# A change to a kernel

A Trainium2 kernel in raw Bass for eight cores. Each change is traced through the code before it is run; then its result is given, and at the end why.

## The inputs

From the reference program:

~~~python
kernel_name = 'mk_seq_preln_d1_jaxref_2048_0aeabf'
def setup_inputs(seed: int = 0):
    np.random.seed(seed)
    _w = jnp.asarray
    def _L0_attn_setup():
        import jax, jax.numpy as jnp
        import numpy as np
        D_MODEL = 2048
        NUM_HEADS = 16
        HEAD_DIM = D_MODEL // NUM_HEADS
        key = jax.random.key(seed)
        ks = jax.random.split(key, 6)
        B, T = (4, 2048)
        x = jax.random.normal(ks[0], (B, T, D_MODEL), dtype=jnp.float32)
        s = 1.0 / np.sqrt(D_MODEL)
        Wq = jax.random.normal(ks[1], (D_MODEL, D_MODEL), dtype=jnp.float32) * s
        Wk = jax.random.normal(ks[2], (D_MODEL, D_MODEL), dtype=jnp.float32) * s
        Wv = jax.random.normal(ks[3], (D_MODEL, D_MODEL), dtype=jnp.float32) * s
        Wo = jax.random.normal(ks[4], (D_MODEL, D_MODEL), dtype=jnp.float32) * s
        bo = jax.random.normal(ks[5], (D_MODEL,), dtype=jnp.float32) * 0.01
        return {'x': x, 'Wq': Wq, 'Wk': Wk, 'Wv': Wv, 'Wo': Wo, 'bo': bo}
    _L0_attn_in = _L0_attn_setup()
    def _L0_ffn_setup():
        import jax, jax.numpy as jnp
        import numpy as np
        B, S, H, I, E, TOP_K, NS = (2, 2048, 2048, 1408, 8, 2, 2)
        SI = I * NS
        INIT = 0.02
        key = jax.random.key(seed)
        ks = jax.random.split(key, 9)
        f32 = jnp.float32
        return {'hidden_states': jax.random.normal(ks[0], (B, S, H), f32), 'router_w': jax.random.normal(ks[1], (E, H), f32) * INIT, 'gate_w': jax.random.normal(ks[2], (E, H, I), f32) * INIT, 'up_w': jax.random.normal(ks[3], (E, H, I), f32) * INIT, 'down_w': jax.random.normal(ks[4], (E, I, H), f32) * INIT, 's_gate_w': jax.random.normal(ks[5], (H, SI), f32) * INIT, 's_gate_b': jnp.zeros((SI,), f32), 's_up_w': jax.random.normal(ks[6], (H, SI), f32) * INIT, 's_up_b': jnp.zeros((SI,), f32), 's_down_w': jax.random.normal(ks[7], (SI, H), f32) * INIT, 's_down_b': jnp.zeros((H,), f32)}
    _L0_ffn_in = _L0_ffn_setup()
    _d = {
        "L0_attn_x": _L0_attn_in["x"],
        "L0_attn_Wq": _L0_attn_in["Wq"],
        "L0_attn_Wk": _L0_attn_in["Wk"],
        "L0_attn_Wv": _L0_attn_in["Wv"],
        "L0_attn_Wo": _L0_attn_in["Wo"],
        "L0_attn_bo": _L0_attn_in["bo"],
        "L0_ffn_router_w": _L0_ffn_in["router_w"],
        "L0_ffn_gate_w": _L0_ffn_in["gate_w"],
        "L0_ffn_up_w": _L0_ffn_in["up_w"],
        "L0_ffn_down_w": _L0_ffn_in["down_w"],
        "L0_ffn_s_gate_w": _L0_ffn_in["s_gate_w"],
        "L0_ffn_s_gate_b": _L0_ffn_in["s_gate_b"],
        "L0_ffn_s_up_w": _L0_ffn_in["s_up_w"],
        "L0_ffn_s_up_b": _L0_ffn_in["s_up_b"],
        "L0_ffn_s_down_w": _L0_ffn_in["s_down_w"],
        "L0_ffn_s_down_b": _L0_ffn_in["s_down_b"],
    }
    _x0 = _d["L0_attn_x"]
    _d["L0_attn_x"] = jax.random.normal(jax.random.fold_in(jax.random.key(seed), 1), (2, 8192, 2048), dtype=_x0.dtype)
    del _x0
    return _d
~~~

## The kernel

This version passes the check below. Parts that the changes do not touch are left out, as marked.

~~~python
import numpy as np
from contextlib import ExitStack
import concourse.bass as bass
import concourse.mybir as mybir
from concourse.bass_utils import run_bass_kernel_spmd
F32 = mybir.dt.float32
BF16 = mybir.dt.bfloat16
AF = mybir.ActivationFunctionType
ALU = mybir.AluOpType
AX = mybir.AxisListType.X
B, T, D = 2, 8192, 2048
NE, II, SI = 8, 1408, 2816
NI = II // 128
NSI = SI // 128
ND = D // 128
EPS = 1e-5
ISC = float(1.0 / np.sqrt(128.0))
TCORE = 2048
TH = 1024
NG = 16
NX, NL, NS = 8, 5, 12
NU = (NE + 2) * NI
NDN = (NE + 2) * 16
NWD = NE + 2
def up_index(hf, e, i):
    return hf * NU + e * NI + i
def down_index(hf, e, ut, k):
    return hf * NDN + e * 16 + ut * 2 + k
def build():
    nc = bass.Bass("TRN2", target_bir_lowering=False)
    def din(name, shape):
        return nc.dram_tensor(name, shape, F32, kind="ExternalInput").ap()
# ... lines 33 to 51 left out
    out = nc.dram_tensor("out", [TCORE, D], F32, kind="ExternalOutput").ap()
    qT_d = nc.dram_tensor("qT_d", [512, T], BF16, kind="Internal").ap()
    kT_d = nc.dram_tensor("kT_d", [512, T], BF16, kind="Internal").ap()
    v_d = nc.dram_tensor("v_d", [4, 128, T], BF16, kind="Internal").ap()
    scr1_d = nc.dram_tensor("scr1_d", [128, ND * TH], BF16, kind="Internal").ap()
    top = ExitStack()
    def sem(name):
        return top.enter_context(nc.semaphore("s_" + name))
    def sems(name, n):
        return [sem(f"{name}{i}") for i in range(n)]
    s_const, s_rw, s_wqkv, s_ones = sem("const"), sem("rw"), sem("wqkv"), sem("ones")
    s_xin = sems("xin", NX)
    s_nm, s_sd, s_ln = sem("nm"), sem("sd"), sem("ln")
    s_tr, s_lnT, s_mm, s_qkv = sem("tr"), sem("lnT"), sem("mm"), sem("qkv")
    s_st = sems("st", NS)
    s_qld, s_kld, s_vld = sem("qld"), sem("kld"), sem("vld")
    s_sc, s_ex, s_pv, s_lnd, s_rec = sem("sc"), sem("ex"), sem("pv"), sem("lnd"), sem("rec")
    s_ctx, s_ctr, s_scr, s_spill = sem("ctx"), sem("ctr"), sem("scr"), sem("spill")
    s_wo = sems("wo", ND)
    s_bo, s_rl = sem("bo"), sem("rl")
    s_res = sems("res", 8)
    s_op, s_oadd = sem("op"), sem("oadd")
    s_nm2, s_sd2, s_ln2 = sem("nm2"), sem("sd2"), sem("ln2")
    s_tr2, s_ln2T, s_lg, s_lgc, s_sel = sem("tr2"), sem("ln2T"), sem("lg"), sem("lgc"), sem("sel")
    s_e1, s_comb, s_ptr, s_cmbT = sem("e1"), sem("comb"), sem("ptr"), sem("cmbT")
    s_crow, s_cbm, s_cb = sem("crow"), sem("cbm"), sem("cb")
    s_gld, s_uld = sems("gld", 2), sems("uld", 2)
    s_dld = sems("dld", NI)
    s_gmm, s_umm, s_act, s_t2 = sem("gmm"), sem("umm"), sem("act"), sem("t2")
    s_dmm, s_dadd, s_sdb = sem("dmm"), sem("dadd"), sem("sdb")
    s_out = sem("out")
    s_vf, s_af = sem("vf"), sem("af")
    def sb(es, name, shape, dt=F32):
        return es.enter_context(nc.sbuf_tensor(name, shape, dt))
    def ps(es, name, shape, dt=F32):
        return es.enter_context(nc.psum_tensor(name, shape, dt))
    identb = sb(top, "identb", [128, 128], BF16)
    identf_sb = sb(top, "identf_sb", [128, 128])
    onesb = sb(top, "onesb", [128, 128], BF16)
    onesf_sb = sb(top, "onesf_sb", [1, 128])
    sgb_sb = sb(top, "sgb_sb", [128, NSI])
    sub_sb = sb(top, "sub_sb", [128, NSI])
    rwT = sb(top, "rwT", [128, ND * NE], BF16)
    eps_c = sb(top, "eps_c", [128, 1])
    with ExitStack() as es:
        wq_sb = sb(es, "wq_sb", [128, 4 * D], BF16)
        wk_sb = sb(es, "wk_sb", [128, 4 * D], BF16)
        wv_sb = sb(es, "wv_sb", [128, 4 * D], BF16)
        xa = [sb(es, f"xa{i}", [128, D]) for i in range(NX)]
        junk = sb(es, "junk", [128, D])
        lntm = [sb(es, f"lntm{i}", [128, D], BF16) for i in range(NL)]
# ... lines 103 to 105 left out
        st_nm = sb(es, "st_nm", [128, 8])
        st_sq = sb(es, "st_sq", [128, 8])
        st_sd = sb(es, "st_sd", [128, 8])
        st_rs = sb(es, "st_rs", [128, 8])
        p1tr = [ps(es, f"p1tr{i}", [128, 1024], BF16) for i in range(4)]
        p1mm = [ps(es, f"p1mm{i}", [128, 512]) for i in range(2)]
    s1h = [sb(top, f"s1h{i}", [128, D]) for i in range(8)]
    combT = sb(top, "combT", [128, TH])
    with ExitStack() as es:
        scrT = [sb(es, f"scrT{i}", [128, ND * TH], BF16) for i in range(2)]
        with ExitStack() as e2:
            qT = sb(e2, "qT", [128, T], BF16)
            kT = sb(e2, "kT", [128, T], BF16)
            v_tm = sb(e2, "v_tm", [128, T], BF16)
            wT = [sb(e2, f"wT{i}", [128, 1024], BF16) for i in range(2)]
            ctx_sb = [sb(e2, f"ctx{i}", [128, 1024], BF16) for i in range(2)]
            lnD = sb(e2, "lnD", [128, 1024])
            recip = sb(e2, "recip", [128, 1024])
            psS = [ps(e2, f"psS{i}", [128, 1024]) for i in range(2)]
            ps_sums = ps(e2, "ps_sums", [128, 1024])
            ps_ctx = ps(e2, "ps_ctx", [128, 1024])
    vtA = [psS[0][:, 0:64].bitcast(BF16), psS[0][:, 512:576].bitcast(BF16)]
    with ExitStack() as es:
        scr = sb(es, "scr", [128, ND * TH], BF16)
        wo_sb = [sb(es, f"wo{i}", [128, D], BF16) for i in range(ND)]
        bo_sb = sb(es, "bo_sb", [1, D])
        psP = [ps(es, f"psP{i}", [128, D]) for i in range(2)]
    with ExitStack() as es:
        ln2T = sb(es, "ln2T", [128, ND * TH], BF16)
        silu_sb = sb(es, "silu_sb", [128, TH])
        with ExitStack() as e4:
            ln2tm = [sb(e4, f"ln2tm{i}", [128, D], BF16) for i in range(8)]
            junk2 = sb(e4, "junk2", [128, D])
# ... lines 139 to 145 left out
            comb = [sb(e4, f"comb{i}", [128, 8]) for i in range(2)]
            p4tr = [ps(e4, f"p4tr{i}", [128, 1024], BF16) for i in range(4)]
            ps_lg = [ps(e4, f"ps_lg{i}", [128, 512]) for i in range(2)]
            ps_pt = ps(e4, "ps_pt", [128, 512])
        A = sb(es, "A_sb", [128, NI * TH], BF16)
        u7 = sb(es, "u7", [128, TH])
        wd_sb = sb(es, "wd_sb", [128, NI * D], BF16)
        row = sb(es, "row", [1, D])
        cb_sb = sb(es, "cb_sb", [128, TH])
        gw_r = [sb(es, f"gw{i}", [128, D], BF16) for i in range(2)]
        uw_r = [sb(es, f"uw{i}", [128, D], BF16) for i in range(2)]
        psG = [ps(es, f"psG{i}", [128, TH]) for i in range(2)]
        psU = [ps(es, f"psU{i}", [128, TH]) for i in range(2)]
    def out_rows(hf, ut):
        base = 1024 * hf + 512 * (ut // 4) + (ut % 4)
        return slice(base, base + 509, 4)
    def sync_program(sy):
        def load_x(g):
            for k in range(4):
                tt = 4 * g + k
                if tt >= NX:
                    sy.wait_ge(s_ln, tt - NX + 1)
                sy.dma_start(out=xa[tt % NX][:], in_=x[128 * tt:128 * (tt + 1), :]).then_inc(s_xin[tt % NX], 16)
        def store_qkv(g):
            for j in range(12):
                sy.wait_ge(s_qkv, 12 * g + j + 1)
                if j < 8:
                    dst = (qT_d, kT_d)[j // 4]
                    sy.dma_start(out=dst[128 * (j % 4):128 * (j % 4 + 1), 512 * g:512 * (g + 1)],
                                 in_=stage[j][:]).then_inc(s_st[j], 16)
                else:
                    tt = 4 * g + j - 8
                    for hl in range(4):
                        sy.dma_start(out=v_d[hl][:, 128 * tt:128 * (tt + 1)],
                                     in_=stage[j][:, 128 * hl:128 * (hl + 1)]).then_inc(s_st[j], 16)
        load_x(0)
        load_x(1)
        for g in range(NG):
            if g + 2 < NG:
                load_x(g + 2)
            store_qkv(g)
        for j in range(NS):
            sy.wait_ge(s_st[j], (16 if j < 8 else 64) * NG)
        for h in range(4):
            if h > 0:
                sy.wait_ge(s_sc, 512 * h)
            sy.dma_start(out=qT[:], in_=qT_d[128 * h:128 * (h + 1), :]).then_inc(s_qld, 16)
            sy.dma_start(out=kT[:], in_=kT_d[128 * h:128 * (h + 1), :]).then_inc(s_kld, 16)
            if h > 0:
                sy.wait_ge(s_pv, 512 * h)
            sy.dma_start(out=v_tm[:], in_=v_d[h]).then_inc(s_vld, 16)
        sy.wait_ge(s_scr, 256)
        sy.dma_start(out=scr1_d, in_=scrT[1][:]).then_inc(s_spill, 16)
        for hf in range(2):
            if hf == 1:
                sy.wait_ge(s_dadd, NDN)
                sy.wait_ge(s_dmm, NDN)
                sy.dma_start(out=scr[:], in_=scr1_d).then_inc(s_rl, 16)
            sy.dma_start(out=bo_sb[:], in_=bo_row).then_inc(s_bo, 16)
            if hf == 1:
                sy.wait_ge(s_out, 128)
            for ut in range(8):
                sy.dma_start(out=s1h[ut][:], in_=xres[out_rows(hf, ut), :]).then_inc(s_res[ut], 16)
            for e in range(NE):
                if e == 0:
                    sy.wait_ge(s_cmbT, 8 * (hf + 1))
                else:
                    sy.wait_ge(s_cbm, 8 * hf + e)
                sy.dma_start(out=row[0:1, 0:TH], in_=combT[e:e + 1, :]).then_inc(s_crow, 16)
            sy.wait_ge(s_cbm, 8 * (hf + 1))
            sy.dma_start(out=row[:], in_=sdb).then_inc(s_sdb, 16)
        sy.wait_ge(s_out, 256)
    def pool_program(g):
        for dst, src in ((identb, identf), (identf_sb, identf), (onesf_sb, onesf),
                         (sgb_sb, sgb_t), (sub_sb, sub_t)):
            g.dma_start(out=dst[:], in_=src).then_inc(s_const, 16)
        for w_sb, w_in in ((wq_sb, wq), (wk_sb, wk)):
            for oc in range(4):
                g.dma_start(out=w_sb[:, oc * D:(oc + 1) * D].rearrange("p (d c) -> p d c", c=128),
                            in_=w_in[oc]).then_inc(s_wqkv, 16)
        g.dma_start(out=wv_sb[:].rearrange("p (d c) -> p d c", c=512), in_=wv).then_inc(s_wqkv, 16)
        g.dma_start(out=rwT[:], in_=rwt).then_inc(s_rw, 16)
        def load_up(u, src_g, src_u):
            if u >= 2:
                g.wait_ge(s_umm, u - 1)
            g.dma_start(out=gw_r[u % 2][:].rearrange("p (d c) -> p d c", c=128),
                        in_=src_g).then_inc(s_gld[u % 2], 16)
            g.dma_start(out=uw_r[u % 2][:].rearrange("p (d c) -> p d c", c=128),
                        in_=src_u).then_inc(s_uld[u % 2], 16)
        for hf in range(2):
            if hf == 0:
                g.wait_ge(s_scr, 256)
                g.wait_ge(s_spill, 16)
            else:
                g.wait_ge(s_dadd, NDN)
                g.wait_ge(s_dmm, NDN)
            for d in range(ND):
                g.dma_start(out=wo_sb[d][:], in_=wo[d]).then_inc(s_wo[d], 16)
            for e in range(NE):
                for i in range(NI):
                    if i == 0 and e == 0:
                        g.wait_ge(s_cmbT, 8 * (hf + 1))
                    load_up(up_index(hf, e, i), gw[e, i], uw[e, i])
                    if i == 0 and e > 0:
                        g.wait_ge(s_dmm, down_index(hf, e, 0, 0))
                    g.dma_start(out=wd_sb[:, i * D:(i + 1) * D], in_=dw[e, i]).then_inc(s_dld[i], 16)
# ... lines 252 to 257 left out
    def tensor_program(t):
        t.wait_ge(s_const, 80)
        def transposes(g):
            for d in range(ND):
                n = 16 * g + d
                if n >= 4:
                    t.wait_ge(s_lnT, n - 3)
                for k in range(4):
                    tt = 4 * g + k
                    if d == 0:
                        t.wait_ge(s_ln, tt + 1)
                    ins = t.transpose(p1tr[d % 4][:, 128 * k:128 * (k + 1)],
                                      lntm[tt % NL][:, 128 * d:128 * (d + 1)], identb[:])
                ins.then_inc(s_tr, 1)
        def project(g):
            for j in range(12):
                n = 12 * g + j
                if n >= 2:
                    t.wait_ge(s_qkv, n - 1)
                for d in range(ND):
                    if j == 0:
                        t.wait_ge(s_lnT, 16 * g + d + 1)
                    act = lnT[g % 2][:, 512 * d:512 * (d + 1)]
                    if j < 8:
                        w_sb = (wq_sb, wk_sb)[j // 4]
                        lhs = w_sb[:, (j % 4) * D + 128 * d:(j % 4) * D + 128 * (d + 1)]
                        ins = t.matmul(p1mm[n % 2][:], lhs, act, start=(d == 0), stop=(d == ND - 1))
                    else:
                        k = j - 8
                        ins = t.matmul(p1mm[n % 2][:], lnT[g % 2][:, 512 * d + 128 * k:512 * d + 128 * (k + 1)],
                                       wv_sb[:, 512 * d:512 * (d + 1)], start=(d == 0), stop=(d == ND - 1))
                ins.then_inc(s_mm, 1)
        transposes(0)
        t.wait_ge(s_wqkv, 144)
        for g in range(NG):
            project(g)
            if g + 1 < NG:
                transposes(g + 1)
        def ctx_transposes(c):
            t.wait_ge(s_ctx, c + 1)
            t.wait_ge(s_ex, 64 * (c + 1))
            for dl in range(8):
                n = 8 * c + dl
                if n >= 2:
                    t.wait_ge(s_scr, n - 1)
                t.transpose(vtA[dl % 2][:], ctx_sb[c % 2][:, 128 * dl:128 * (dl + 1)], identb[:]).then_inc(s_ctr, 1)
        for h in range(4):
            for qc in range(8):
                c = 8 * h + qc
                if qc > 0:
                    ctx_transposes(c - 1)
                def scores(j):
                    n = 64 * c + j
                    if n >= 2:
                        t.wait_ge(s_ex, n - 1)
                    if j == 0:
                        t.wait_ge(s_scr, 8 * c)
                        if qc == 0:
                            t.wait_ge(s_qld, 16 * (h + 1))
                            t.wait_ge(s_kld, 16 * (h + 1))
                    for n2 in range(2):
                        ins = t.matmul(psS[j % 2][:, 512 * n2:512 * (n2 + 1)], kT[:, 128 * j:128 * (j + 1)],
                                       qT[:, 1024 * qc + 512 * n2:1024 * qc + 512 * (n2 + 1)],
                                       start=True, stop=True)
                    ins.then_inc(s_sc, 1)
                scores(0)
                scores(1)
                for j in range(64):
                    t.wait_ge(s_ex, 64 * c + j + 1)
                    if j == 0:
                        if qc == 0:
                            t.wait_ge(s_vld, 16 * (h + 1))
                        if c > 0:
                            t.wait_ge(s_lnd, c)
                            t.wait_ge(s_ctx, c)
                    for n2 in range(2):
                        t.matmul(ps_sums[:, 512 * n2:512 * (n2 + 1)], onesb[:],
                                 wT[j % 2][:, 512 * n2:512 * (n2 + 1)], start=(j == 0), stop=(j == 63))
                    for n2 in range(2):
                        ins = t.matmul(ps_ctx[:, 512 * n2:512 * (n2 + 1)], v_tm[:, 128 * j:128 * (j + 1)],
                                       wT[j % 2][:, 512 * n2:512 * (n2 + 1)], start=(j == 0), stop=(j == 63))
                    ins.then_inc(s_pv, 1)
                    if j + 2 < 64:
                        scores(j + 2)
            ctx_transposes(8 * h + 7)
        for hf in range(2):
            t.wait_ge(s_bo, 16 * (hf + 1))
            if hf == 0:
                t.wait_ge(s_scr, 256)
                t.wait_ge(s_lnd, 32)
                t.wait_ge(s_ctx, 32)
            else:
                t.wait_ge(s_rl, 16)
                t.wait_ge(s_dadd, NDN)
            for ut in range(8):
                n = 8 * hf + ut
                if ut >= 2:
                    t.wait_ge(s_oadd, n - 1)
                for q in range(4):
                    t.matmul(psP[ut % 2][:, 512 * q:512 * (q + 1)], onesf_sb[:],
                             bo_sb[0:1, 512 * q:512 * (q + 1)], start=True, stop=False)
                for d in range(ND):
                    if ut == 0:
                        t.wait_ge(s_wo[d], 16 * (hf + 1))
                    src = scrT[0] if hf == 0 else scr
                    for q in range(4):
                        ins = t.matmul(psP[ut % 2][:, 512 * q:512 * (q + 1)],
                                       src[:, d * TH + 128 * ut:d * TH + 128 * (ut + 1)],
                                       wo_sb[d][:, 512 * q:512 * (q + 1)], start=False, stop=(d == ND - 1))
                ins.then_inc(s_op, 1)
            t.wait_ge(s_oadd, 8 * (hf + 1))
            if hf == 0:
                t.wait_ge(s_rw, 16)
            for ut in range(8):
                n = 8 * hf + ut
                t.wait_ge(s_ln2, n + 1)
                for d in range(ND):
# ... lines 375 to 377 left out
                    t.transpose(p4tr[m % 4][:, 0:128], ln2tm[ut][:, 128 * d:128 * (d + 1)],
                                identb[:]).then_inc(s_tr2, 1)
                if ut >= 1:
                    t.wait_ge(s_comb, n)
# ... lines 382 to 386 left out
                for d in range(ND):
                    t.wait_ge(s_ln2T, 16 * n + d + 1)
                    ins = t.matmul(ps_lg[ut % 2][:, 0:8], ln2T[:, d * TH + 128 * ut:d * TH + 128 * (ut + 1)],
                                   rwT[:, 8 * d:8 * (d + 1)], start=(d == 0), stop=(d == ND - 1))
                ins.then_inc(s_lg, 1)
# ... lines 392 to 431 left out
            for e in range(NE):
# ... lines 433 to 441 left out
                for i in range(NI):
                    up(up_index(hf, e, i))
                down(e, False)
            for ih in range(2):
                t.wait_ge(s_dadd, down_index(hf, NE + ih, 0, 0))
# ... lines 447 to 451 left out
    def scalar_program(s):
        fences = [0]
        def own(ins):
            fences[0] += 1
            ins.then_inc(s_af, 1)
            s.wait_ge(s_af, fences[0])
        s.wait_ge(s_ones, 1)
        def squares(g):
            p = 4 * (g % 2)
            s.wait_ge(s_nm, g + 1)
            for k in range(4):
                own(s.activation(junk[:], xa[(4 * g + k) % NX][:], AF.Square,
                                 bias=st_nm[:, p + k:p + k + 1], accum_out=st_sq[:, p + k:p + k + 1]))
            for k in range(4):
                ins = s.activation(st_sd[:, p + k:p + k + 1], st_sq[:, p + k:p + k + 1], AF.Sqrt,
                                   scale=1.0 / D, bias=eps_c[:])
            ins.then_inc(s_sd, 1)
        def evacuate(g):
            for j in range(12):
                n = 12 * g + j
                s.wait_ge(s_mm, n + 1)
                if g > 0:
                    s.wait_ge(s_st[j], (16 if j < 8 else 64) * g)
                s.activation(stage[j][:], p1mm[n % 2][:], AF.Copy).then_inc(s_qkv, 1)
        squares(0)
        for g in range(NG):
            if g + 1 < NG:
                squares(g + 1)
            evacuate(g)
        for c in range(32):
            for j in range(64):
                n = 64 * c + j
                s.wait_ge(s_sc, n + 1)
                if n >= 2:
                    s.wait_ge(s_pv, n - 1)
                s.activation(wT[j % 2][:], psS[j % 2][:], AF.Exp, scale=ISC).then_inc(s_ex, 1)
            s.wait_ge(s_pv, 64 * (c + 1))
            s.activation(lnD[:], ps_sums[:], AF.Ln).then_inc(s_lnd, 1)
            s.wait_ge(s_lnd, c + 1)
            if c > 0:
                s.wait_ge(s_ctx, c)
            s.activation(recip[:], lnD[:], AF.Exp, scale=-1.0).then_inc(s_rec, 1)
        for hf in range(2):
            for grp in range(4):
                s.wait_ge(s_nm2, 4 * hf + grp + 1)
                for ut in (2 * grp, 2 * grp + 1):
                    own(s.activation(junk2[:], s1h[ut][:], AF.Square, bias=s2[:, 8 + ut:9 + ut],
                                     accum_out=s2[:, 16 + ut:17 + ut]))
                for ut in (2 * grp, 2 * grp + 1):
                    ins = s.activation(s2[:, 24 + ut:25 + ut], s2[:, 16 + ut:17 + ut], AF.Sqrt,
                                       scale=1.0 / D, bias=eps_c[:])
                ins.then_inc(s_sd2, 1)
            for ut in range(8):
                p = ut % 2
                s.wait_ge(s_sel, 8 * hf + ut + 1)
                s.activation(e1t[p][:], lg[p][:], AF.Exp, bias=cstat[p][:, 1:2]).then_inc(s_e1, 1)
            s.wait_ge(s_cmbT, 8 * (hf + 1))
            for e in range(NE):
# ... lines 510 to 524 left out
    def vector_program(v):
        fences = [0]
        def own(ins):
            fences[0] += 1
            ins.then_inc(s_vf, 1)
            v.wait_ge(s_vf, fences[0])
        v.memset(onesb[:], 1.0)
        v.memset(eps_c[:], EPS).then_inc(s_ones, 1)
        def norm(g):
            p = 4 * (g % 2)
            for k in range(4):
                tt = 4 * g + k
                v.wait_ge(s_xin[tt % NX], 16 * (tt // NX + 1))
            if g >= 2:
                v.wait_ge(s_sd, g - 1)
            for k in range(4):
                ins = v.reduce_sum(st_sr[:, p + k:p + k + 1], xa[(4 * g + k) % NX][:], axis=AX)
            own(ins)
            ins = v.tensor_scalar_mul(st_nm[:, p:p + 4], st_sr[:, p:p + 4], -1.0 / D)
            ins.then_inc(s_nm, 1)
            v.wait_ge(s_sd, g + 1)
            own(v.reciprocal(st_rs[:, p:p + 4], st_sd[:, p:p + 4]))
            for k in range(4):
                tt = 4 * g + k
                if tt >= NL:
                    v.wait_ge(s_tr, 16 * ((tt - NL) // 4 + 1))
                v.tensor_scalar(lntm[tt % NL][:], xa[tt % NX][:], st_nm[:, p + k:p + k + 1],
                                st_rs[:, p + k:p + k + 1], ALU.add, ALU.mult).then_inc(s_ln, 1)
            if g >= 2:
                v.wait_ge(s_mm, 12 * (g - 1))
            for d in range(ND):
                v.wait_ge(s_tr, 16 * g + d + 1)
                v.tensor_copy(lnT[g % 2][:, 512 * d:512 * (d + 1)], p1tr[d % 4][:, 0:512]).then_inc(s_lnT, 1)
        for g in range(NG):
            norm(g)
        def scr_copies(c):
            h, qc = c // 8, c % 8
            for dl in range(8):
                v.wait_ge(s_ctr, 8 * c + dl + 1)
                col = (8 * (qc % 2) + dl) * TH + 512 * (h % 2) + 128 * (qc // 2)
                v.tensor_copy(scrT[h // 2][:, col:col + 128], vtA[dl % 2][:]).then_inc(s_scr, 1)
        for h in range(4):
            for qc in range(8):
                c = 8 * h + qc
                if qc > 0:
                    scr_copies(c - 1)
                v.wait_ge(s_rec, c + 1)
                if c >= 2:
                    v.wait_ge(s_ctr, 8 * (c - 1))
                v.tensor_mul(ctx_sb[c % 2][:], ps_ctx[:], recip[:]).then_inc(s_ctx, 1)
            scr_copies(8 * h + 7)
        for hf in range(2):
            for ut in range(8):
                n = 8 * hf + ut
                v.wait_ge(s_op, n + 1)
                v.wait_ge(s_res[ut], 16 * (hf + 1))
                v.tensor_tensor(s1h[ut][:], s1h[ut][:], psP[ut % 2][:], ALU.add).then_inc(s_oadd, 1)
            v.wait_ge(s_oadd, 8 * (hf + 1))
            for grp in range(4):
                a, b = 2 * grp, 2 * grp + 2
                for ut in (a, a + 1):
                    ins = v.reduce_sum(s2[:, ut:ut + 1], s1h[ut][:], axis=AX)
                own(ins)
                v.tensor_scalar_mul(s2[:, 8 + a:8 + b], s2[:, a:b], -1.0 / D).then_inc(s_nm2, 1)
                v.wait_ge(s_sd2, 4 * hf + grp + 1)
                own(v.reciprocal(s2[:, 32 + a:32 + b], s2[:, 24 + a:24 + b]))
                for ut in (a, a + 1):
                    v.tensor_scalar(ln2tm[ut][:], s1h[ut][:], s2[:, 8 + ut:9 + ut],
                                    s2[:, 32 + ut:33 + ut], ALU.add, ALU.mult).then_inc(s_ln2, 1)
            own(v.memset(pad[:], 0.0))
            for ut in range(8):
                n, p = 8 * hf + ut, ut % 2
                for d in range(ND):
                    m = 16 * n + d
                    v.wait_ge(s_tr2, m + 1)
                    v.tensor_copy(ln2T[:, d * TH + 128 * ut:d * TH + 128 * (ut + 1)],
                                  p4tr[m % 4][:, 0:128]).then_inc(s_ln2T, 1)
                if ut >= 1:
# ... lines 603 to 606 left out
                v.wait_ge(s_lgc, n + 1)
                own(v.max(out=top8[p][:], in_=lg[p][:]))
                v.tensor_scalar_mul(cstat[p][:, 1:2], top8[p][:, 0:1], -1.0)
                own(v.tensor_single_scalar(cstat[p][:, 0:1], top8[p][:, 2:3], top8[p][:, 1:2], ALU.add))
                own(v.tensor_scalar_mul(cstat[p][:, 0:1], cstat[p][:, 0:1], 0.5))
                own(v.tensor_scalar_sub(sel[p][:], lg[p][:], cstat[p][:, 0:1]))
                own(v.tensor_scalar_mul(sel[p][:], sel[p][:], 1e7))
                own(v.tensor_scalar_min(sel[p][:], sel[p][:], 1.0))
                v.tensor_scalar_max(sel[p][:], sel[p][:], 0.0).then_inc(s_sel, 1)
                v.wait_ge(s_sel, n + 1)
# ... lines 617 to 624 left out
            def add_down(e):
                for ut in range(8):
                    pair = psG if ut % 2 == 0 else psU
                    for k in range(2):
                        n = down_index(hf, e, ut, k)
                        v.wait_ge(s_dmm, n + 1)
                        if n % NDN >= 16:
                            v.wait_ge(s_dadd, n - 15)
                        v.tensor_tensor(s1h[ut][:, 1024 * k:1024 * (k + 1)], s1h[ut][:, 1024 * k:1024 * (k + 1)],
                                        pair[k][:], ALU.add).then_inc(s_dadd, 1)
            for e in range(NE):
                c = 8 * hf + e
# ... lines 637 to 640 left out
                for i in range(NI):
# ... lines 642 to 644 left out
                    own(v.tensor_mul(silu_sb[:], silu_sb[:], psU[u % 2][:]))
                    v.tensor_mul(A[:, i * TH:(i + 1) * TH], silu_sb[:], cb_sb[:]).then_inc(s_t2, 1)
                add_down(e)
            for ih in range(2):
                for i in range(NI):
                    u = up_index(hf, NE + ih, i)
                    v.wait_ge(s_act, u + 1)
                    v.tensor_mul(A[:, i * TH:(i + 1) * TH], silu_sb[:], u7[:]).then_inc(s_t2, 1)
                add_down(NE + ih)
    with nc.Block() as blk:
# ... lines 655 to 667 left out
    def restage_w(w):
        noc = w.shape[1] // 128
        return np.ascontiguousarray(w.reshape(ND, 128, noc, 128).transpose(2, 1, 0, 3))
# ... lines 671 to 690 left out
def kernel(**inputs):
    nc = build()
    in_maps = [_restage(inputs, c) for c in range(8)]
    res = run_bass_kernel_spmd(nc, in_maps, core_ids=list(range(8)))
    out = np.empty((B, T, D), np.float32)
    for c in range(8):
        b, qd = c // 4, c % 4
        out[b, TCORE * qd:TCORE * (qd + 1)] = res.results[c]["out"]
    return out
~~~

## The check

Each version is built for the chip and then run in the instruction-level simulator with its race detector on. The run must end, and the outputs must be finite and agree with the reference within bounds. A version can fail by a data race, a semaphore race, a deadlock, NaN or inf, wrong values, a read of memory that it has not written, or a refusal by the build. The simulator fills memory that was never written with NaN and refuses most reads of bytes that still belong to an earlier tile.

## Change 1, to the kernel above

~~~diff
--- before.py
+++ after.py
@@ -22,6 +22,20 @@
 NU = (NE + 2) * NI
 NDN = (NE + 2) * 16
 NWD = NE + 2
+NCH = 64
+GSIZE = (3,) * 20 + (2, 2)
+GBASE = tuple(sum(GSIZE[:i]) for i in range(22))
+NGP = 22
+NW = 6
+POOL_GROUPS = (2, 5, 8, 11, 14, 17)
+DVE_GROUPS = tuple(i for i in range(20) if i not in POOL_GROUPS)
+PV_SLOTS = tuple((() if i < 3 else (i - 3,) if i < 7 else (4, 5) if i == 7 else (i - 2,) if i < 11
+                  else (9, 10) if i == 11 else (i - 1,) if i < 15 else (14, 15) if i == 15 else (i,))
+                 for i in range(22))
+def dve_adds(n):
+    return 13 * (n // NGP) + max(DVE_GROUPS.index(n % NGP), 1)
+def pool_adds(n):
+    return 6 * (n // NGP) + POOL_GROUPS.index(n % NGP) + 1
 def up_index(hf, e, i):
     return hf * NU + e * NI + i
 def down_index(hf, e, ut, k):
@@ -64,8 +78,9 @@
     s_nm, s_sd, s_ln = sem("nm"), sem("sd"), sem("ln")
     s_tr, s_lnT, s_mm, s_qkv = sem("tr"), sem("lnT"), sem("mm"), sem("qkv")
     s_st = sems("st", NS)
-    s_qld, s_kld, s_vld = sem("qld"), sem("kld"), sem("vld")
-    s_sc, s_ex, s_pv, s_lnd, s_rec = sem("sc"), sem("ex"), sem("pv"), sem("lnd"), sem("rec")
+    s_qld, s_kld, s_vld = sems("qld", 4), sems("kld", 2), sems("vld", 2)
+    s_sc, s_ex, s_pv = sem("sc"), sem("ex"), sem("pv")
+    s_vadd, s_padd, s_pred, s_red, s_sum = sem("vadd"), sem("padd"), sem("pred"), sem("red"), sem("sum")
     s_ctx, s_ctr, s_scr, s_spill = sem("ctx"), sem("ctr"), sem("scr"), sem("spill")
     s_wo = sems("wo", ND)
     s_bo, s_rl = sem("bo"), sem("rl")
@@ -80,7 +95,7 @@
     s_gmm, s_umm, s_act, s_t2 = sem("gmm"), sem("umm"), sem("act"), sem("t2")
     s_dmm, s_dadd, s_sdb = sem("dmm"), sem("dadd"), sem("sdb")
     s_out = sem("out")
-    s_vf, s_af = sem("vf"), sem("af")
+    s_vf, s_af, s_gf = sem("vf"), sem("af"), sem("gf")
     def sb(es, name, shape, dt=F32):
         return es.enter_context(nc.sbuf_tensor(name, shape, dt))
     def ps(es, name, shape, dt=F32):
@@ -93,6 +108,7 @@
     sub_sb = sb(top, "sub_sb", [128, NSI])
     rwT = sb(top, "rwT", [128, ND * NE], BF16)
     eps_c = sb(top, "eps_c", [128, 1])
+    ones_sq = sb(top, "ones_sq", [128, 128])
     with ExitStack() as es:
         wq_sb = sb(es, "wq_sb", [128, 4 * D], BF16)
         wk_sb = sb(es, "wk_sb", [128, 4 * D], BF16)
@@ -109,22 +125,24 @@
         st_rs = sb(es, "st_rs", [128, 8])
         p1tr = [ps(es, f"p1tr{i}", [128, 1024], BF16) for i in range(4)]
         p1mm = [ps(es, f"p1mm{i}", [128, 512]) for i in range(2)]
+    with ExitStack() as es:
+        kT = [sb(es, f"kT{i}", [128, T], BF16) for i in range(2)]
+        v_tm = [sb(es, f"v_tm{i}", [128, T], BF16) for i in range(2)]
+        qr = [sb(es, f"qr{i}", [128, 512], BF16) for i in range(4)]
+        scrT = [sb(es, f"scrT{i}", [128, ND * TH], BF16) for i in range(2)]
+        wT = [sb(es, f"wT{i}", [128, 1536], BF16) for i in range(NW)]
+        acc_v = sb(es, "acc_v", [128, 1536])
+        acc_p = sb(es, "acc_p", [128, 1536])
+        red_v = sb(es, "red_v", [128, 512])
+        red_p = sb(es, "red_p", [128, 512])
+        recip = sb(es, "recip", [128, 512])
+        ctx_sb = [sb(es, f"ctx{i}", [128, 512], BF16) for i in range(2)]
+        psS = [ps(es, f"psS{i}", [128, 1536]) for i in range(2)]
+        ps_ctx = ps(es, "ps_ctx", [128, 512])
+        ps_aux = ps(es, "ps_aux", [128, 512])
+    vt = ps_aux[:, 0:256].bitcast(BF16)
     s1h = [sb(top, f"s1h{i}", [128, D]) for i in range(8)]
     combT = sb(top, "combT", [128, TH])
-    with ExitStack() as es:
-        scrT = [sb(es, f"scrT{i}", [128, ND * TH], BF16) for i in range(2)]
-        with ExitStack() as e2:
-            qT = sb(e2, "qT", [128, T], BF16)
-            kT = sb(e2, "kT", [128, T], BF16)
-            v_tm = sb(e2, "v_tm", [128, T], BF16)
-            wT = [sb(e2, f"wT{i}", [128, 1024], BF16) for i in range(2)]
-            ctx_sb = [sb(e2, f"ctx{i}", [128, 1024], BF16) for i in range(2)]
-            lnD = sb(e2, "lnD", [128, 1024])
-            recip = sb(e2, "recip", [128, 1024])
-            psS = [ps(e2, f"psS{i}", [128, 1024]) for i in range(2)]
-            ps_sums = ps(e2, "ps_sums", [128, 1024])
-            ps_ctx = ps(e2, "ps_ctx", [128, 1024])
-    vtA = [psS[0][:, 0:64].bitcast(BF16), psS[0][:, 512:576].bitcast(BF16)]
     with ExitStack() as es:
         scr = sb(es, "scr", [128, ND * TH], BF16)
         wo_sb = [sb(es, f"wo{i}", [128, D], BF16) for i in range(ND)]
@@ -186,15 +204,24 @@
             store_qkv(g)
         for j in range(NS):
             sy.wait_ge(s_st[j], (16 if j < 8 else 64) * NG)
-        for h in range(4):
-            if h > 0:
-                sy.wait_ge(s_sc, 512 * h)
-            sy.dma_start(out=qT[:], in_=qT_d[128 * h:128 * (h + 1), :]).then_inc(s_qld, 16)
-            sy.dma_start(out=kT[:], in_=kT_d[128 * h:128 * (h + 1), :]).then_inc(s_kld, 16)
-            if h > 0:
-                sy.wait_ge(s_pv, 512 * h)
-            sy.dma_start(out=v_tm[:], in_=v_d[h]).then_inc(s_vld, 16)
-        sy.wait_ge(s_scr, 256)
+        def load_kv(h):
+            if h >= 2:
+                sy.wait_ge(s_sc, 16 * NGP * (h - 1))
+            sy.dma_start(out=kT[h % 2][:], in_=kT_d[128 * h:128 * (h + 1), :]).then_inc(s_kld[h % 2], 16)
+            if h >= 2:
+                sy.wait_ge(s_pv, 16 * NGP * (h - 1))
+            sy.dma_start(out=v_tm[h % 2][:], in_=v_d[h]).then_inc(s_vld[h % 2], 16)
+        for c in range(NCH):
+            h, qc = c // 16, c % 16
+            if c >= 4:
+                sy.wait_ge(s_sc, NGP * (c - 3))
+            sy.dma_start(out=qr[c % 4][:], in_=qT_d[128 * h:128 * (h + 1), 512 * qc:512 * (qc + 1)]).then_inc(
+                s_qld[c % 4], 16)
+            if c == 0:
+                load_kv(0)
+            if qc == 4 and h < 3:
+                load_kv(h + 1)
+        sy.wait_ge(s_scr, NCH)
         sy.dma_start(out=scr1_d, in_=scrT[1][:]).then_inc(s_spill, 16)
         for hf in range(2):
             if hf == 1:
@@ -225,6 +252,23 @@
                             in_=w_in[oc]).then_inc(s_wqkv, 16)
         g.dma_start(out=wv_sb[:].rearrange("p (d c) -> p d c", c=512), in_=wv).then_inc(s_wqkv, 16)
         g.dma_start(out=rwT[:], in_=rwt).then_inc(s_rw, 16)
+        def own(ins, n):
+            ins.then_inc(s_gf, 1)
+            g.wait_ge(s_gf, n)
+        for c in range(NCH):
+            for k, grp in enumerate(POOL_GROUPS):
+                n = NGP * c + grp
+                g.wait_ge(s_ex, n + 1)
+                if k == 0:
+                    ins = g.tensor_copy(acc_p[:], wT[n % NW][:])
+                else:
+                    ins = g.tensor_tensor(acc_p[:], acc_p[:], wT[n % NW][:], ALU.add)
+                ins.then_inc(s_padd, 1)
+                g.wait_ge(s_padd, pool_adds(n))
+            if c > 0:
+                g.wait_ge(s_red, c)
+            own(g.tensor_tensor(red_p[:], acc_p[:, 0:512], acc_p[:, 512:1024], ALU.add), c + 1)
+            g.tensor_tensor(red_p[:], red_p[:], acc_p[:, 1024:1536], ALU.add).then_inc(s_pred, 1)
         def load_up(u, src_g, src_u):
             if u >= 2:
                 g.wait_ge(s_umm, u - 1)
@@ -234,7 +278,6 @@
                         in_=src_u).then_inc(s_uld[u % 2], 16)
         for hf in range(2):
             if hf == 0:
-                g.wait_ge(s_scr, 256)
                 g.wait_ge(s_spill, 16)
             else:
                 g.wait_ge(s_dadd, NDN)
@@ -293,59 +336,70 @@
             project(g)
             if g + 1 < NG:
                 transposes(g + 1)
+        def scores(n):
+            c, grp = n // NGP, n % NGP
+            h = c // 16
+            if n >= 2:
+                t.wait_ge(s_ex, n - 1)
+            if grp == 0:
+                t.wait_ge(s_qld[c % 4], 16 * (c // 4 + 1))
+                if c % 16 == 0:
+                    t.wait_ge(s_kld[h % 2], 16 * (h // 2 + 1))
+            for u in range(GSIZE[grp]):
+                j = GBASE[grp] + u
+                ins = t.matmul(psS[n % 2][:, 512 * u:512 * (u + 1)], kT[h % 2][:, 128 * j:128 * (j + 1)],
+                               qr[c % 4][:], start=True, stop=True)
+            ins.then_inc(s_sc, 1)
+        def values(n):
+            c, grp = n // NGP, n % NGP
+            h = c // 16
+            t.wait_ge(s_ex, n + 1)
+            if grp == 0:
+                if c % 16 == 0:
+                    t.wait_ge(s_vld[h % 2], 16 * (h // 2 + 1))
+                if c > 0:
+                    t.wait_ge(s_ctx, c)
+            for u in range(GSIZE[grp]):
+                j = GBASE[grp] + u
+                ins = t.matmul(ps_ctx[:], v_tm[h % 2][:, 128 * j:128 * (j + 1)], wT[n % NW][:, 512 * u:512 * (u + 1)],
+                               start=(j == 0), stop=(j == 63))
+            ins.then_inc(s_pv, 1)
+        def sums_of_group(n):
+            t.wait_ge(s_ex, n + 1)
+            if n % NGP == 20 and n > NGP:
+                t.wait_ge(s_scr, n // NGP)
+            for u in range(2):
+                t.matmul(ps_aux[:], onesb[:], wT[n % NW][:, 512 * u:512 * (u + 1)],
+                         start=(n % NGP == 20 and u == 0), stop=False)
+        def sums_end(c):
+            t.wait_ge(s_red, c + 1)
+            t.matmul(ps_aux[:], ones_sq[:], red_v[:], start=False, stop=True).then_inc(s_sum, 1)
         def ctx_transposes(c):
             t.wait_ge(s_ctx, c + 1)
-            t.wait_ge(s_ex, 64 * (c + 1))
-            for dl in range(8):
-                n = 8 * c + dl
-                if n >= 2:
-                    t.wait_ge(s_scr, n - 1)
-                t.transpose(vtA[dl % 2][:], ctx_sb[c % 2][:, 128 * dl:128 * (dl + 1)], identb[:]).then_inc(s_ctr, 1)
-        for h in range(4):
-            for qc in range(8):
-                c = 8 * h + qc
-                if qc > 0:
+            for k in range(4):
+                ins = t.transpose(vt[:, 128 * k:128 * (k + 1)], ctx_sb[c % 2][:, 128 * k:128 * (k + 1)], identb[:])
+            ins.then_inc(s_ctr, 1)
+        scores(0)
+        scores(1)
+        for c in range(NCH):
+            for grp in range(NGP):
+                n = NGP * c + grp
+                if n + 2 < NGP * NCH:
+                    scores(n + 2)
+                if grp == 0 and c > 0:
+                    sums_end(c - 1)
+                if grp == 5 and c > 0:
                     ctx_transposes(c - 1)
-                def scores(j):
-                    n = 64 * c + j
-                    if n >= 2:
-                        t.wait_ge(s_ex, n - 1)
-                    if j == 0:
-                        t.wait_ge(s_scr, 8 * c)
-                        if qc == 0:
-                            t.wait_ge(s_qld, 16 * (h + 1))
-                            t.wait_ge(s_kld, 16 * (h + 1))
-                    for n2 in range(2):
-                        ins = t.matmul(psS[j % 2][:, 512 * n2:512 * (n2 + 1)], kT[:, 128 * j:128 * (j + 1)],
-                                       qT[:, 1024 * qc + 512 * n2:1024 * qc + 512 * (n2 + 1)],
-                                       start=True, stop=True)
-                    ins.then_inc(s_sc, 1)
-                scores(0)
-                scores(1)
-                for j in range(64):
-                    t.wait_ge(s_ex, 64 * c + j + 1)
-                    if j == 0:
-                        if qc == 0:
-                            t.wait_ge(s_vld, 16 * (h + 1))
-                        if c > 0:
-                            t.wait_ge(s_lnd, c)
-                            t.wait_ge(s_ctx, c)
-                    for n2 in range(2):
-                        t.matmul(ps_sums[:, 512 * n2:512 * (n2 + 1)], onesb[:],
-                                 wT[j % 2][:, 512 * n2:512 * (n2 + 1)], start=(j == 0), stop=(j == 63))
-                    for n2 in range(2):
-                        ins = t.matmul(ps_ctx[:, 512 * n2:512 * (n2 + 1)], v_tm[:, 128 * j:128 * (j + 1)],
-                                       wT[j % 2][:, 512 * n2:512 * (n2 + 1)], start=(j == 0), stop=(j == 63))
-                    ins.then_inc(s_pv, 1)
-                    if j + 2 < 64:
-                        scores(j + 2)
-            ctx_transposes(8 * h + 7)
+                if grp >= 20:
+                    sums_of_group(n)
+                for k in PV_SLOTS[grp]:
+                    values(NGP * c + k)
+        sums_end(NCH - 1)
+        ctx_transposes(NCH - 1)
         for hf in range(2):
             t.wait_ge(s_bo, 16 * (hf + 1))
             if hf == 0:
-                t.wait_ge(s_scr, 256)
-                t.wait_ge(s_lnd, 32)
-                t.wait_ge(s_ctx, 32)
+                t.wait_ge(s_scr, NCH)
             else:
                 t.wait_ge(s_rl, 16)
                 t.wait_ge(s_dadd, NDN)
@@ -478,19 +532,17 @@
             if g + 1 < NG:
                 squares(g + 1)
             evacuate(g)
-        for c in range(32):
-            for j in range(64):
-                n = 64 * c + j
-                s.wait_ge(s_sc, n + 1)
-                if n >= 2:
-                    s.wait_ge(s_pv, n - 1)
-                s.activation(wT[j % 2][:], psS[j % 2][:], AF.Exp, scale=ISC).then_inc(s_ex, 1)
-            s.wait_ge(s_pv, 64 * (c + 1))
-            s.activation(lnD[:], ps_sums[:], AF.Ln).then_inc(s_lnd, 1)
-            s.wait_ge(s_lnd, c + 1)
-            if c > 0:
-                s.wait_ge(s_ctx, c)
-            s.activation(recip[:], lnD[:], AF.Exp, scale=-1.0).then_inc(s_rec, 1)
+        for n in range(NGP * NCH):
+            s.wait_ge(s_sc, n + 1)
+            old = n - NW
+            if old >= 0:
+                s.wait_ge(s_pv, old + 1)
+                if old % NGP in POOL_GROUPS:
+                    s.wait_ge(s_padd, pool_adds(old))
+                elif old % NGP in DVE_GROUPS:
+                    s.wait_ge(s_vadd, dve_adds(old))
+            w = 512 * GSIZE[n % NGP]
+            s.activation(wT[n % NW][:, 0:w], psS[n % 2][:, 0:w], AF.Exp, scale=ISC).then_inc(s_ex, 1)
         for hf in range(2):
             for grp in range(4):
                 s.wait_ge(s_nm2, 4 * hf + grp + 1)
@@ -529,6 +581,7 @@
             ins.then_inc(s_vf, 1)
             v.wait_ge(s_vf, fences[0])
         v.memset(onesb[:], 1.0)
+        v.memset(ones_sq[:], 1.0)
         v.memset(eps_c[:], EPS).then_inc(s_ones, 1)
         def norm(g):
             p = 4 * (g % 2)
@@ -557,22 +610,40 @@
                 v.tensor_copy(lnT[g % 2][:, 512 * d:512 * (d + 1)], p1tr[d % 4][:, 0:512]).then_inc(s_lnT, 1)
         for g in range(NG):
             norm(g)
-        def scr_copies(c):
-            h, qc = c // 8, c % 8
-            for dl in range(8):
-                v.wait_ge(s_ctr, 8 * c + dl + 1)
-                col = (8 * (qc % 2) + dl) * TH + 512 * (h % 2) + 128 * (qc // 2)
-                v.tensor_copy(scrT[h // 2][:, col:col + 128], vtA[dl % 2][:]).then_inc(s_scr, 1)
-        for h in range(4):
-            for qc in range(8):
-                c = 8 * h + qc
-                if qc > 0:
-                    scr_copies(c - 1)
-                v.wait_ge(s_rec, c + 1)
-                if c >= 2:
-                    v.wait_ge(s_ctr, 8 * (c - 1))
-                v.tensor_mul(ctx_sb[c % 2][:], ps_ctx[:], recip[:]).then_inc(s_ctx, 1)
-            scr_copies(8 * h + 7)
+        def add_groups(c, lo, hi):
+            for k in range(lo, hi):
+                n = NGP * c + DVE_GROUPS[k]
+                v.wait_ge(s_ex, n + 1)
+                if k == 0:
+                    continue
+                first = wT[(n - 1) % NW] if k == 1 else acc_v
+                v.tensor_tensor(acc_v[:], first[:], wT[n % NW][:], ALU.add).then_inc(s_vadd, 1)
+                v.wait_ge(s_vadd, dve_adds(n))
+        def turn(c):
+            h, qc = c // 16, c % 16
+            dst = scrT[h // 2][:].rearrange("p (d t) -> p d t", t=TH)
+            off = 512 * (h % 2) + 128 * (qc // 4)
+            v.wait_ge(s_ctr, c + 1)
+            v.tensor_copy(dst[:, 4 * (qc % 4):4 * (qc % 4) + 4, off:off + 128],
+                          vt.rearrange("p (d t) -> p d t", t=128)).then_inc(s_scr, 1)
+        for c in range(NCH):
+            add_groups(c, 0, 4)
+            if c > 0:
+                turn(c - 1)
+            add_groups(c, 4, 14)
+            if c > 0:
+                v.wait_ge(s_sum, c)
+            own(v.tensor_tensor(red_v[:], acc_v[:, 0:512], acc_v[:, 512:1024], ALU.add))
+            own(v.tensor_tensor(red_v[:], red_v[:], acc_v[:, 1024:1536], ALU.add))
+            v.wait_ge(s_pred, c + 1)
+            v.tensor_tensor(red_v[:], red_v[:], red_p[:], ALU.add).then_inc(s_red, 1)
+            v.wait_ge(s_sum, c + 1)
+            own(v.reciprocal(recip[:], ps_aux[:]))
+            v.wait_ge(s_pv, NGP * (c + 1))
+            if c >= 2:
+                v.wait_ge(s_ctr, c - 1)
+            v.tensor_mul(ctx_sb[c % 2][:], ps_ctx[:], recip[:]).then_inc(s_ctx, 1)
+        turn(NCH - 1)
         for hf in range(2):
             for ut in range(8):
                 n = 8 * hf + ut
~~~

### Trace

1. Hunks, in order.
 - Constants: GSIZE, GBASE, PV_SLOTS, group tuples, `dve_adds`, `pool_adds`.
 - Semaphores: s_qld x4, s_kld x2, s_vld x2; s_lnd and s_rec go; s_vadd, s_padd, s_pred, s_red, s_sum, s_gf come.
 - Buffers: `ones_sq`; new attention scope; PSUM psS 2x1536, ps_ctx, ps_aux, view `vt`; s1h and combT move after that scope.
 - Sync: 64 chunks of 512 queries. Pool: sums six groups per chunk.
 - Tensor: scores, values, sums and transposes by slots. Scalar: one exp per group. Vector: adds, reduction, reciprocal, `turn`.

2. Constants by hand. GSIZE sums to 20*3 + 2*2 = 64 key blocks, and GBASE[21] = 62. DVE_GROUPS is 0,1,3,4,6,7,9,10,12,13,15,16,18,19: 14 groups, 13 adds, because group 0 enters with group 1. `max(index, 1)` covers group 0. PV_SLOTS lists 0..21 once each in rising order, so s_pv counts groups in order.

3. Space. Scope bytes per partition: kT 32768, v_tm 32768, qr 4096, scrT 65536, wT 18432, accumulators 12288, red 4096, recip 2048, ctx 2048; total 174080, far under the limit. PSUM is 3+3+1+1 = 8 banks, exactly full.

4. Do the moved s1h and combT overwrite live data? s1h takes 65536 bytes, exactly kT and v_tm; combT takes the qr bytes; scr then starts at 69632, where scrT[0] starts. wo covers scrT[1], wT, the accumulators and red_v; bo_sb covers red_p, recip and ctx. Sync loads s1h and bo only after `sy.wait_ge(s_scr, NCH)`. Count 64 needs turn(63), hence s_ctr 64, s_ctx 64, s_pv 1408, s_pred 64 and every exp, so all readers are finished. Pool loses its s_scr wait but keeps `g.wait_ge(s_spill, 16)`, which follows sync's s_scr wait and the read of scrT[1]. scr is first written in hf 1, behind s_dadd and s_dmm. The overlap is ordered.

5. Entry from the first phase. scores(0) writes banks that p1tr and p1mm held. It waits s_qld[0] and s_kld[0], issued after all s_st totals, which need all 192 evacuations, hence all projections and lnT copies. wT, acc_p and acc_v are first written downstream of s_sc. Nothing from phase one is still live there.

6. Loads. For c=4, sync waits s_sc 22, all scores of chunk 0, before rewriting qr[0]; for c=63, 22*60. load_kv(2) at c=20 waits s_sc and s_pv 352, the end of head 0, and queries through chunk 20 are already issued, so PE can get there. Totals 16*(c//4+1) and 16*(h//2+1) match per-slot counts, and each slot's next load follows a wait that PE passes only after the previous load. No two loads of one semaphore are in flight.

7. wT reuse. Exp n overwrites group n-6 after s_pv, plus s_padd or s_vadd. For n=6: s_pv 1 and s_vadd 1, the add that reads groups 0 and 1. For n=8: old=2, s_padd 1. Groups 20 and 21 are read by sums_of_group before their values on PE, whose matmuls complete in program order, as the Trainium skill's TensorE page states, so s_pv covers them. The narrow groups' unwritten tail columns are read by nobody: both adders stop at group 19.

8. Is there a cycle? Slot g needs exp g before scores(g+2), hence values g-6 from an earlier slot: exp 6 needs value 0 (slot 3), exp 10 needs value 4 (slot 7). Across chunks: slot 0 of c+1 needs exp of its group 0, whose old group is 16 of c, a DVE add made before reduction. sums_end(c) waits s_red c+1, which needs groups through 19 of c and s_pred. Slot 3's value 0 waits s_ctx c+1; DVE has s_sum from slot 0 and s_pv 22(c+1) from slot 21. DVE's turn(c) sits after groups 0,1,3,4 and waits for the transposes of slot 5, which need exp 5 and s_ctx c+1. Exp 12 needs group 6, added after turn. The chain advances; the tail calls sums_end(63), ctx_transposes(63) and turn(63).

9. ps_aux carries both sums and vt. The sums group starts at slot 20 after `t.wait_ge(s_scr, n // NGP)`, so the previous vt was read. It ends at slot 0 of the next chunk; no transpose falls between. Transposes of c wait s_ctx c+1, after the own reciprocal read ps_aux. The four transposes fill 512 BF16 elements in aligned even runs. The bank is never open to PE and DVE at once, and ps_ctx is held by s_ctx.

10. Values. The denominator is the three 512-column thirds of acc_v and acc_p, plus blocks 60..63 through onesb, and `ones_sq` sums over partitions with both operands F32. Exps have no maximum subtracted, as before. For the layout, tile 4*qc+k gives d=4*(qc%4)+k and column 128*(qc//4); the old form 8*qc+dl maps to the same places. Writers exist: ones_sq is memset before the s_ones increment, ahead of everything through ACT.

11. Same-engine hazards. DVE: acc_v adds wait s_vadd; both red_v steps that read acc_v are own; the third is followed by s_sum, which needs s_red. recip is rewritten only after a later s_sum, whose chain passes s_ctx. Pool: each accumulation waits s_padd, the first red_p step waits s_gf, and rewriting red_p waits s_red c.

12. One access is thinner: the second red_p step reads acc_p[:,1024:1536], and the next chunk's `g.tensor_copy(acc_p[:], ...)` waits only s_ex 22(c+1)+3. That exp needs old group 18 of c, not s_pred. So is this write after read unordered? Both are Pool instructions on the same partitions, and the Trainium skill's GPSIMD page says core k starts instruction N+1 when it finishes its share of N; the stale-read warning concerns partitions of different cores, which do not occur here. The order holds by queue and core, though no semaphore repeats it.

13. Legality. Pool operands are all SBUF; DVE two-input operations take at most one PSUM input; ACT reads three contiguous banks; PE outputs are one bank each. Left-out hidden lines belong to other phases, and nothing printed there names a removed semaphore.

14. Weighing: no value, deadlock or space fault appears. The riskiest new access is Pool's rewrite of acc_p, closed by per-core order from `g.tensor_tensor(red_p[:], red_p[:], acc_p[:, 1024:1536], ALU.add)` to the copy; a detector that wants a semaphore there would report a data race. The forecast is a pass, with that as the main doubt.

Verdict before the run: it passes the check (chance of passing: 75 in 100).

### Result

The version failed with a data race.

~~~text
RaceCondition: Single-core race (core 0)
WRITE(acc_p) without proper synchronization with prior op READ(acc_p) which is Pool instruction #27, but this WRITE is only synchronized with Pool instructions through #26.
Prior Instruction I-988 :  PL TensorTensor out=[dt.float32@red_p_set:[[512, 128], [1, 512]]] in=[dt.float32@red_p_set:[[512, 128], [1, 512]], dt.float32@acc_p_set+1024:[[1536, 128], [1, 512]]] op=AluOpType.add  update:S[s_pred]++1
Current Instruction I-990 :  PL TensorCopy out=[dt.float32@acc_p_set:[[1536, 128], [1, 1536]]] in=[dt.bfloat16@wT0_set:[[1536, 128], [1, 1536]]]  update:S[s_padd]++1
~~~

## Trying a fix

Step 12 already names this pair and step 14 the doubt. READ(acc_p), Pool instruction #27, is I-988, updating s_pred; the WRITE is I-990, the next chunk's tensor_copy, synchronized only through #26. A wait for s_pred at c before that copy must supply the missing order.

~~~diff
--- before.py
+++ after.py
@@ -261,4 +261,6 @@
                 g.wait_ge(s_ex, n + 1)
                 if k == 0:
+                    if c > 0:
+                        g.wait_ge(s_pred, c)
                     ins = g.tensor_copy(acc_p[:], wT[n % NW][:])
                 else:
~~~

Chunk c-1 ends by raising s_pred to c, so the wait covers the read of acc_p before the copy rewrites it. It needs only an earlier Pool instruction, so it adds no cycle, and it takes no space. The rewrites of acc_v, red_v, red_p, recip, ctx_sb and wT each have a wait chain. The remaining doubt is a later fault, in PSUM or in values, that the early stop hid. Chance of passing: 85 in 100.

The patched version passed the check.

The pass confirms that the missing order was the whole failure under this check; a chip was not run. The wait is a real order and removes the reported race; by the GPSIMD page the order on a chip held without it. It gives up any overlap of the copy with the preceding reduction step. `g.wait_ge(s_red, c)`, moved ahead of the copy, would order it too, through DVE's wait for `s_pred`, but would hold Pool for DVE's last reduction; that form was not run.

## Why change 1 failed

By the message, an earlier Pool instruction does not count as ordered through queue order alone, and here a wait, direct or through another engine's chain, for its completion was missing. Before the change PE summed into `ps_sums`, so no Pool accumulator needed a guard.

On a chip, both operands start at partition 0 over 128 partitions, so each core meets only its own partitions. The Trainium skill's GPSIMD page has a core start the next instruction after its share of the last. By that page only the checker objects.

The trace in hindsight. Step 12 went wrong for this check. It found the exact pair, then closed with "The order holds by queue and core, though no semaphore repeats it." It assumed that the detector credits Pool's program order between two instructions.

The printed code argued against that. The other dependent Pool pairs there are fenced: `g.wait_ge(s_padd, pool_adds(n))` after each accumulation, `own(..., c + 1)` between the two reduction steps, and `g.wait_ge(s_red, c)` before `red_p` is rewritten. The check also states that the race detector is on, so order on the chip was not enough for a pass.

Step 11 listed those fences, yet did not test the second reduction step against the next trip's copy. Step 14 named the right outcome as a doubt and ranked it below a pass. Step 5 has a slip that does not bear on the failure: taken in allocation order, `scores(0)` writes only the first three banks, all of `p1tr`, and the banks of `p1mm` fall to `scores(1)`, behind the same waits. The byte totals in steps 3 and 4 and the wait arithmetic in steps 7 and 12 recount correctly, and the patched version leaves them as they are.

To carry over. To carry over, when a change adds a Pool loop that reuses an accumulator, check that a wait, direct or through another engine's chain, for the completion of the last read in one trip, or an explicit drain of Pool, stands before the first write of the next; in this check, queue order alone did not count.
